# A change to a kernel

A Trainium2 kernel in Tile. Each change is traced through the code before it is run; then its result is given, and at the end why.

## The inputs

From the reference program:

~~~python
kernel_name = 'mk_seq_preln_d1_jaxref_r4_7d0c1f'
~~~

The reference program's inputs, by name, type and shape:

~~~text
L0_attn_dense: float32 [4, 1024, 256]
L0_attn_adj_rows: int32 [32768]
L0_attn_adj_cols: int32 [32768]
L0_attn_adj_vals: float32 [32768]
L0_attn_wq: float32 [256, 64]
L0_attn_wk: float32 [256, 64]
L0_attn_wv_w: float32 [256, 256]
L0_attn_wv_b: float32 [256]
L0_attn_qkv_w: float32 [256, 1536]
L0_attn_out_w: float32 [512, 256]
L0_attn_out_b: float32 [256]
L0_attn_conv_w: float32 [8, 1, 33, 1]
L0_ffn_Wr: float32 [8, 256]
L0_ffn_W1: float32 [8, 1024, 256]
L0_ffn_W2: float32 [8, 256, 1024]
L0_ffn_W3: float32 [8, 1024, 256]
~~~

## The kernel

This version passes the check below. Parts that the changes do not touch are left out, as marked.

~~~python
from contextlib import ExitStack, nullcontext
import concourse.bass as bass
import concourse.tile as tile
from concourse import bass_isa, mybir
from concourse._compat import with_exitstack
F32 = mybir.dt.float32
BF16 = mybir.dt.bfloat16
I32 = mybir.dt.int32
AF = mybir.ActivationFunctionType
ALU = mybir.AluOpType
AX = mybir.AxisListType
PSUM = bass.MemoryType.PSUM
DRAM = bass.MemoryType.DRAM
P = 128
B, N, D = 4, 1024, 256
NT = N // P
KD = D // P
H, DH, M = 8, 64, 64
NP = H // 2
GL = P // (N // M)
CK = 33
CW = P + CK - 1
E = 32768
EC = E // P
CC = 88
CD = 80
EG = 8
DQ = 64
PL = 2
REST = 8
KB = 22
NX, FF = 8, 1024
NF = FF // P
NR = NX - 1
REG = B * N
HP = P // 2
SP = 64
NQ = 14
NH = 2
S0 = 2 * NQ + NH
NS = S0 + 10
TAIL = (S0 + 4, S0 + 6)
ASIDE = S0 + 2
EMPTY = (NR * REG) // HP
ROWS = NR * REG + 8 * P
PINV = 6
EPS = 1e-5
# ... lines 48 to 68 left out
):
    nc = tc.nc
    mm = nc.tensor.matmul
    def pool(name, bufs=1, **kw):
        return tc.tile_pool(name=name, bufs=bufs, **kw)
# ... lines 74 to 78 left out
    xa = const.tile([P, NT, B, D], F32, name="xa")
# ... lines 80 to 85 left out
    zero = eb.tile([P, N // 2], F32, name="zero")
    nc.gpsimd.memset(zero, 0.0)
    tok_i = const.tile([P, NT * B], I32, name="tok_i")
    nc.gpsimd.iota(tok_i, pattern=[[P, NT], [N, B]], base=0, channel_multiplier=1)
    eps = const.tile([P, 1], F32, name="eps")
    nc.vector.memset(eps, EPS)
    root = const.tile([P, 1], F32, name="root")
    nc.scalar.activation(root, eps, AF.Sqrt)
    upto = eb.tile([P, EC], F32, name="upto")
    nc.vector.memset(upto, 1.0)
    ramp = eb.tile([P, EC], F32, name="ramp")
    nc.vector.tensor_tensor_scan(ramp, upto, upto, 0.0, ALU.mult, ALU.add)
    iota = const.tile([P, P], F32, name="iota")
    nc.vector.tensor_scalar(iota, ramp[:, 0:P], -1.0, None, ALU.add)
    own = const.tile([P, 1], F32, name="own")
    for q in range(0, P, 32):
        nc.vector.memset(own[q : q + 32], float(q))
    turn32 = eb.tile([P, 32], F32, name="turn32")
    nc.vector.transpose(turn32, iota[:, 0:32])
    nc.vector.tensor_tensor(own, own, turn32[:, 0:1], ALU.add)
    ident = const.tile([P, P], F32, name="ident")
    nc.vector.tensor_scalar(ident, iota, own, None, ALU.is_equal)
    slot = eb.tile([P, EC], I32, name="slot")
    nc.vector.tensor_scalar(slot, ramp, -1.0, float(EC + 64), ALU.mult, ALU.add)
    ones = const.tile([P, P], F32, name="ones")
    nc.gpsimd.memset(ones, 1.0)
    desc = const.tile([P, NX - 1], F32, name="desc")
    nc.vector.tensor_scalar(desc, iota[:, : NX - 1], -1.0, float(NX - 1), ALU.mult, ALU.add)
    identb = const.tile([P, P], BF16, name="identb")
    nc.scalar.copy(identb, ident)
    def norm_stats(xt, t, what, bs):
        B = bs.stop - bs.start
        what += str(bs.start)
        mv = main.tile([P, B, 2], F32, tag="mv", name=f"mv{what}{t}", bufs=2)
        for b in range(B):
            st = main.tile([P, 6], F32, tag="st", name=f"st{what}{t}_{b}", bufs=4)
            nc.vector.bn_stats(st, xt[:, bs.start + b, :])
            nc.vector.bn_aggr(mv[:, b, :], st)
        rstd = main.tile([P, B], F32, tag="rstd", name=f"rstd{what}{t}")
        nmr = main.tile([P, B], F32, tag="nmr", name=f"nmr{what}{t}")
        std = main.tile([P, B], F32, tag="std", name=f"std{what}{t}", bufs=2)
# ... lines 127 to 129 left out
        return rstd, nmr
    def evac(i, dst, src, scale=None):
        if i % 2:
            if scale is None:
                nc.scalar.copy(dst, src)
            else:
                nc.scalar.activation(dst, src, AF.Copy, scale=scale)
        elif scale is None:
            nc.vector.tensor_copy(dst, src)
        else:
            nc.vector.tensor_scalar_mul(dst, src, scale)
    scattered = []
    xg = const.tile([P, NT, D], F32, name="xg")
    a_d = [dram.tile([N * N, 1], F32, name=f"a_d{i}") for i in range(PL)]
    k_d = dram.tile([N, DQ], F32, name="k_d")
    y_d = dram.tile([B * N, D], F32, name="y_d")
    meta_d = dram.tile([ROWS, 4], F32, name="meta_d")
    conv_d = dram.tile([H, P * (CW + 1)], F32, name="conv_d")
    val_d = dram.tile([N, B, D], F32, name="val_d")
    edges_end = ctx.enter_context(ExitStack())
    ed = edges_end.enter_context(pool("edges"))
    row_lo = hw.tile([P, EC], BF16, name="row_lo")
    row_lo_x = hw.tile([P, EC, 16], BF16, name="row_lo_x")
    row_hi = hw.tile([P, EC], BF16, name="row_hi")
    last3 = hw.tile([P, 4, EC], BF16, name="last3")
    lasts = ed.tile([P, P], F32, name="lasts")
    lastv = ed.tile([P, NT], F32, name="lastv")
    ar = ed.tile([P, NT], F32, name="ar")
    good = ed.tile([P, NT], F32, name="good")
    qn = ed.tile([P, NT, DQ], F32, name="qn")
    kn = ed.tile([P, NT, DQ], F32, name="kn")
    qkT = ed.tile([P, N], F32, name="qkT")
    keys = [ed.tile([P, EC], F32, name=f"key{i}") for i in range(3)]
    packed = [ed.tile([P, CC], F32, name=f"packed{i}") for i in range(3)]
    cell = ed.tile([P, CD + 1], I32, name="cell")
    pval = ed.tile([P, CD + 1], F32, name="pval")
    most = ed.tile([P, 1], F32, name="most")
    over = ed.tile([P, 1], I32, name="over")
    one_lo = ed.tile([P, CC // 2, 64, 2], BF16, name="one_lo")
    one_hi = ed.tile([P, 16, CC], BF16, name="one_hi")
    def split3(dst, src, tmp):
        for i in range(3):
            nc.vector.tensor_copy(dst(i), src)
            if i < 2:
                nc.vector.tensor_tensor(tmp, src, dst(i), ALU.subtract)
                src = tmp
    def edge_keys(et, rows_i, cols_i, vals, slot):
        def wide(name, dt=F32):
            return et.tile([P, EC], dt, name=name, bufs=1)
# ... lines 179 to 195 left out
        n = et.tile([P, 1], F32, name="n")
# ... lines 197 to 218 left out
    def pick(keys, to, lo=0):
        for key, s in zip(keys, to):
            nc.vector.max(s, key[:, lo:])
            nc.vector.match_replace(key[:, lo:], s, key[:, lo:], 0.0)
    def value(val, picked, b):
        _, b1, b2 = (s.bitcast(I32) for s in picked)
        nc.vector.tensor_scalar(b, b1, 0xFFFF, 16, ALU.bitwise_and, ALU.logical_shift_left)
        nc.vector.tensor_scalar(val.bitcast(I32), b2, 0xFFFF, None, ALU.bitwise_and)
        nc.vector.tensor_tensor(val.bitcast(I32), val.bitcast(I32), b, ALU.bitwise_or)
    def edge_pack(et, cs):
        w = cs.stop - cs.start
        b = et.tile([P, w], I32, tag="pb", name=f"pb{cs.start}", bufs=2)
        none = et.tile([P, w], F32, tag="none", name=f"none{cs.start}", bufs=2)
        first = packed[0][:, cs]
        nc.vector.tensor_scalar(none, first, 0.0, float(N * N), ALU.is_equal, ALU.mult)
        nc.vector.tensor_scalar(b, first.bitcast(I32), N * N - 1, None, ALU.bitwise_and)
        nc.vector.tensor_tensor(cell[:, cs], b, none, ALU.add)
        value(pval[:, cs], [s[:, cs] for s in packed], b)
        scatter(range(cs.start, cs.stop))
    def scatter(cols):
        for i in cols:
# ... lines 240 to 245 left out
            if i and i % REST == 0:
                tc.add_manual_dep(
# ... lines 248 to 252 left out
    def edge_rest(et, ps):
        w = CC - CD
        def some(name, dt=F32, w=w):
            return et.tile([P, w], dt, name=name, bufs=1)
# ... lines 257 to 260 left out
        pt = ps.tile([P, 512], F32, tag="ps", name="prest")
# ... lines 262 to 267 left out
        oh = et.tile([P, P, w], BF16, tag="ohl", name="ohrest")
# ... lines 269 to 271 left out
        bi = et.tile([P, 7, w], I32, name="restb", bufs=1)
# ... lines 273 to 280 left out
        by = et.tile([P, 8, w], BF16, name="rest8", bufs=1)
# ... lines 282 to 300 left out
    def edge_hots(et):
        lo, hi = et.tile([P, CC], BF16, name="lo5"), et.tile([P, CC], BF16, name="hi5")
        b = et.tile([P, CC], I32, name="hb")
        none = et.tile([P, CC], F32, name="hnone")
# ... lines 305 to 323 left out
    def edge_last(et, ps, gs):
        for g in gs:
            cs = slice(g * 16, g * 16 + 16)
            oh = et.tile([P, 16, P], BF16, tag="ohl", name=f"ohl{g}")
# ... lines 328 to 334 left out
            hi = et.tile([P, NT, 16], BF16, tag="hil", name=f"hil{g}")
# ... lines 336 to 339 left out
            rt = et.tile([P, 4, NT, 16], BF16, tag="rtl", name=f"rtl{g}")
# ... lines 341 to 345 left out
            pb = ps.tile([P, 512], F32, tag="ps", name=f"pl3_{g}")
# ... lines 347 to 354 left out
    def dot(sp, dst, g):
        m = sp.tile([P, NT, DQ], F32, tag="m", name="m", bufs=1)
        nc.vector.tensor_tensor(m, g, qn, ALU.mult)
        nc.vector.tensor_reduce(dst, m, AX.X, ALU.add)
    def direct(sp, keys, name, acc, first, last):
        def some(what, dt=F32):
            return sp.tile([P, EG], dt, tag="d" + what, name=f"d{what}{name}")
# ... lines 362 to 366 left out
        kg = sp.tile([P, EG, DQ], F32, tag="kg", name=f"kg{name}", bufs=1)
# ... lines 368 to 377 left out
        oh = sp.tile([P, EG, P], F32, tag="oh", name=f"oh{name}", bufs=1)
# ... lines 379 to 383 left out
        hv = sp.tile([P, EG, NT], F32, tag="hv", name=f"hv{name}")
# ... lines 385 to 390 left out
        for i in range(EG):
            kv = sp.tile([P, NT, DQ], F32, tag="kv", name=f"kv{name}_{i}")
# ... lines 393 to 399 left out
    iotab = hw.tile([P, P], BF16, name="iotab")
    nc.vector.tensor_copy(iotab, iota)
    iota_x = ed.tile([P, P, 16], BF16, name="iota_x")
    nc.scalar.copy(iota_x, iota.unsqueeze(2).to_broadcast([P, P, 16]))
    alpha = const.tile([P, NT], F32, name="alpha")
    nalpha = const.tile([P, NT], F32, name="nalpha")
    val = [None] * NT
    def normed(enc, t):
        rstd, nmr = stats[t]
        for b in range(B):
            nc.scalar.activation(
                enc[:, b, :], x[t][:, b, :], AF.Identity, bias=nmr[:, b : b + 1],
                scale=rstd[:, b : b + 1],
            )
    def added(enc, t):
        nc.vector.tensor_tensor(
            enc, enc, xg[:, t, :].unsqueeze(1).to_broadcast([P, B, D]), ALU.add
        )
        nc.vector.scalar_tensor_tensor(x[t], enc, 2.0, x[t], ALU.mult, ALU.add)
    yT = [None] * NT
    def mixed(t, enc, tile_, ps, tag, beside=None):
        xt = x[t]
        sig, u, y = tile_("sig"), tile_("u"), tile_("enc")
        yt = late.tile([P, KD, B, P], F32, tag="T", name=f"yT{t}")
# ... lines 424 to 432 left out
        for i, bs in enumerate(halves):
# ... lines 434 to 442 left out
            def turn(i=i, bs=bs):
                pt = ps.tile([P, KD, 2, P], F32, tag=tag, name=f"pty{t}_{i}")
                for k in range(KD):
                    for b in range(2):
                        nc.tensor.transpose(
                            pt[:, k, b, :], y[:, bs.start + b, k * P : (k + 1) * P], ident
                        )
                evac(i, yt[:, :, bs, :], pt)
# ... lines 451 to 456 left out
    def turned(tt, xt, name, ps, tag, on=None):
        for k in range(KD):
            pt = ps.tile([P, B, P], F32, tag=tag, name=f"ptv{name}_{k}")
            for b in range(B):
                nc.tensor.transpose(pt[:, b, :], xt[:, b, k * P : (k + 1) * P], ident)
            evac(k if on is None else on, tt[:, k], pt)
        return tt
    def values(t, tt, ps, tag):
        vt = late.tile([P, B, D], F32, tag="T", name=f"val{t}")
        val[t] = vt
        pvs = []
        for b2 in range(2):
            pv = ps.tile([P, 2, D], F32, tag=tag, name=f"pval{t}_{b2}")
# ... lines 470 to 474 left out
        def bias():
            for b2 in range(2):
                nc.vector.tensor_tensor(
                    vt[:, 2 * b2 : 2 * b2 + 2, :], pvs[b2],
                    wvb.unsqueeze(1).to_broadcast([P, 2, D]), ALU.add
                )
        return bias
    with ExitStack() as at:
        wp = at.enter_context(pool("aw"))
# ... lines 484 to 488 left out
        rows_i = eb.tile([P, EC], I32, name="rows_i")
        cols_i = eb.tile([P, EC], I32, name="cols_i")
        vals = eb.tile([P, EC], F32, name="vals")
        for dst, src in ((rows_i, adj_rows), (cols_i, adj_cols), (vals, adj_vals)):
            nc.scalar.dma_start(out=dst, in_=src.rearrange("(p c) -> p c", c=EC))
        qkv_v = qkv_w.rearrange("(k p) f -> p k f", p=P)
        wqk8 = ap.tile([P, KD, 2 * H * DH], F32, name="wqk8", bufs=1)
# ... lines 496 to 503 left out
        wv8 = hw.tile([P, KD, H * DH], F32, name="wv8")
        nc.sync.dma_start(out=wv8, in_=qkv_v[:, :, 2 * H * DH :])
        d0T = wp.tile([P, KD, N], F32, name="d0T")
        band = wp.tile([P, H, CW], F32, name="band")
        wo = wp.tile([P, NP, D], F32, name="wo")
        nc.sync.dma_start(out=wo, in_=out_w.rearrange("(c p) d -> p c d", p=P))
        wqk = wp.tile([P, KD, P], F32, name="wqk")
        nc.sync.dma_start(out=wqk[:, :, 0:DQ], in_=wq.rearrange("(k p) d -> p k d", p=P))
        nc.sync.dma_start(out=wqk[:, :, DQ:], in_=wk.rearrange("(k p) d -> p k d", p=P))
        outb = wp.tile([P, D], F32, name="outb")
        nc.sync.dma_start(out=outb, in_=out_b.partition_broadcast(P))
        outbT = wp.tile([P, KD], F32, name="outbT")
        nc.sync.dma_start(out=outbT, in_=out_b.rearrange("(k p) -> p k", p=P))
        wv_sb = const.tile([P, KD, D], F32, name="wv_sb")
        nc.sync.dma_start(out=wv_sb, in_=wv_w.rearrange("(k p) d -> p k d", p=P))
        wvb = const.tile([P, D], F32, name="wvb")
        nc.sync.dma_start(out=wvb, in_=wv_b.partition_broadcast(P))
        wr_sb = const.tile([P, KD, 32], F32, name="wr_sb")
# ... lines 522 to 534 left out
        free = const.tile([P, ROWS // P // 8, 4], F32, name="free")
        nc.vector.memset(free, 0.0)
        nc.vector.memset(free[:, :, 1:2], float(1 << 20))
        for rows in meta_d.rearrange("(q p c) w -> q p c w", q=8, p=P):
            nc.sync.dma_start(out=rows, in_=free)
        near = ap.tile([P, 4, 32], F32, name="near", bufs=1)
        own_i = ap.tile([P, 1], I32, name="own_i", bufs=1)
        mark = ap.tile([P, 1], F32, name="mark", bufs=1)
# ... lines 543 to 549 left out
        L = N // M
        jbd = ap.tile([P, P], F32, name="jbd", bufs=1)
# ... lines 552 to 554 left out
        qbd = ap.tile([P, NP, B, P], F32, name="qbd", bufs=1)
        kbd = ap.tile([P, NP, P], F32, name="kbd", bufs=1)
        xbd = wp.tile([P, NP, P], F32, name="xbd")
# ... lines 558 to 562 left out
        for i in range(2):
            wt = ap.tile([P, NP, D], F32, name=f"wT{i}", bufs=1)
            wT.append(wt)
            for h2 in range(2):
                pt = ps.tile([P, 2, D], F32, tag="ps", name=f"ptw{i}_{h2}")
# ... lines 568 to 572 left out
        pool_x = psw.tile([P, B, D], F32, tag="wide", name="pool_x")
        pool_m = psz.tile([P, NP, P], F32, tag="pz", name="pool_m")[:, 0, 0:B]
        mva = ap.tile([P, B, NT, 2], F32, name="mva", bufs=1)
        rstda = const.tile([P, NT, B], F32, name="rstda")
        nmra = const.tile([P, NT, B], F32, name="nmra")
        stats = [(rstda[:, t], nmra[:, t]) for t in range(NT)]
        for b in range(B):
            for t in range(NT):
                st = main.tile([P, 6], F32, tag="st", name=f"sta{b}_{t}", bufs=4)
# ... lines 582 to 584 left out
            std = main.tile([P, NT], F32, tag="stda", name=f"stda{b}", bufs=2)
# ... lines 586 to 588 left out
            gw = ap.tile([P, 2, 4, 32], F32, tag="gw", name=f"gw{b}")
# ... lines 590 to 602 left out
        for t in range(NT):
            d0 = ap.tile([P, D], F32, tag="d0", name=f"d0_{t}")
# ... lines 605 to 607 left out
            pt = ps.tile([P, 512], F32, tag="ps", name=f"ptr{t}")[:, 0 : KD * P].rearrange(
# ... lines 609 to 613 left out
        mean_l = ap.tile([M, B], F32, name="mean_l", bufs=1)
        nc.vector.tensor_copy(mean_l, pool_m[0:M])
        pl_x = ap.tile([M, B, D], F32, name="pl_x", bufs=1)
        pT = ap.tile([P, KD, B, M], F32, name="pT", bufs=1)
        pt = ps.tile([P, KD, B, M], F32, tag="ps", name="ptl")
# ... lines 619 to 626 left out
        lane_i = wp.tile([P, 1], I32, name="lane_i")
        nc.vector.tensor_copy(lane_i, own)
        low = const.tile([P, P], F32, name="low")
# ... lines 630 to 637 left out
        def picks(gs):
            for g in gs:
                pick(keys, [s[:, g * 8 : g * 8 + 8] for s in packed], g * 8)
            if gs.start * 8 < CD:
                edge_pack(ed, slice(gs.start * 8, min(gs.stop * 8, CD)))
        picks(range(0, 1))
        picks(range(1, 2))
        klt = ap.tile([P, NP, B, M], F32, name="klt", bufs=1)
        for c in range(NP):
            pl = ps.tile([P, 2, B * M], F32, tag="ps", name=f"pl{c}")
# ... lines 648 to 659 left out
        a2 = ap.tile([P, B * NP, M], F32, name="a2", bufs=1)
        rsum = wp.tile([P, B * NP], F32, name="rsum")
        for h2 in range(2):
            pa2 = ps.tile([P, 8, M], F32, tag="ps", name=f"pa2_{h2}")
# ... lines 664 to 666 left out
            mx = ap.tile([P, 8], F32, tag="mx", name=f"mx2_{h2}")
# ... lines 668 to 671 left out
            sm = ap.tile([P, 8], F32, tag="sm", name=f"sm2_{h2}")
# ... lines 673 to 676 left out
        x2 = wp.tile([P, NP, M], F32, name="x2")
        nc.scalar.copy(x2, a2[:, 0:NP, :])
        g1 = hw.tile([P, KD, H * M], F32, name="g1")
        g3 = hw.tile([P, KD, H * M], F32, name="g3")
        for k in range(KD):
            for dst, wt, l, scale in ((g3, wT[1], qbd[:, :, 0, :], None), (g1, wT[0], kbd, DH ** -0.5)):
                pg = ps.tile([P, NP, P], F32, tag="ps", name="pg_lm")
# ... lines 684 to 687 left out
        woT = ap.tile([P, KD, H * DH], F32, name="woT", bufs=1)
        for k in range(KD):
            pt = ps.tile([P, NP, P], F32, tag="ps", name=f"pto{k}")
# ... lines 691 to 693 left out
        wox = wp.tile([P, NP, P], F32, name="wox")
        pw = ps.tile([P, NP, P], F32, tag="ps", name="pwox")
# ... lines 696 to 700 left out
        pw = ps.tile([P, NP, P], F32, tag="ps", name="pbqk")
# ... lines 702 to 704 left out
        bqk = wp.tile([P, 1], F32, name="bqk")
        nc.scalar.copy(bqk, pw[:, 0, 0:1])
        pcs = psw.tile([P, 2, 512], F32, tag="wide", name="pcs")
# ... lines 708 to 711 left out
        rc = wp.tile([P, 2], F32, name="rc")
        nc.vector.tensor_reduce(rc[:, 0:1], rsum, AX.X, ALU.max)
        nc.vector.tensor_reduce(rc[:, 1:2], pcs, AX.XY, ALU.max)
        rcx = ap.tile([P, 2, P], F32, name="rcx", bufs=1)
        nc.vector.tensor_copy(rcx, rc.unsqueeze(2).to_broadcast([P, 2, P]))
        prc = ps.tile([P, 512], F32, tag="ps", name="prc")[:, 0 : 2 * P].rearrange(
# ... lines 718 to 721 left out
        rcm = wp.tile([P, 2], F32, name="rcm")
        nc.vector.tensor_reduce(rcm, prc, AX.X, ALU.max)
        isc = wp.tile([P, 1], F32, name="isc")
# ... lines 725 to 729 left out
        a1T = ap.tile([P, NP, N], F32, name="a1T", bufs=1)
# ... lines 731 to 735 left out
        def fill():
            def turn(t, h):
                bs = range(max(2 * h, 1), 2 * h + 2)
                enc = fp.tile([P, 2, D], F32, tag="fe", name=f"fe{t}_{h}", bufs=1)
# ... lines 740 to 746 left out
                pt = ps.tile([P, 2, KD, P], F32, tag="ps", name=f"pft{t}_{h}")
# ... lines 748 to 750 left out
                ft = fp.tile([P, 2, KD, P], F32, tag="ft", name=f"ft{t}_{h}")
# ... lines 752 to 759 left out
            for i, (t, h) in enumerate(units):
                pv = ps.tile([P, 2, D], F32, tag="ps", name=f"pfv{t}_{h}")
# ... lines 762 to 765 left out
                vt = fp.tile([P, 2, D], F32, tag="fv", name=f"fv{t}_{h}")
# ... lines 767 to 774 left out
        def zt(tag, name):
            return zp.tile([P, NP, M], F32, tag=tag, name=name, bufs=2 if tag in ("za", "zT") else 1)
        def prod(name, lhsT, rhs):
            pz = psz.tile([P, 2, NP, M], F32, tag="pz", name=name)[:, 0]
            for c in range(NP):
                for j in range(2):
                    r = slice(64 * j, 64 * j + 64)
                    mm(pz[r, c, :], lhsT=lhsT[r, c, :], rhs=rhs[r, c, :], start=True, stop=True)
            return pz
        id2 = wp.tile([P, 1, M], F32, name="id2")
        id13 = wp.tile([P, M], F32, name="id13")
# ... lines 786 to 819 left out
        tok = const.tile([P, NT * B], F32, name="tok")
        nc.vector.tensor_copy(tok, tok_i)
        paired = const.tile([P, 1], F32, name="paired")
        nc.vector.tensor_scalar(paired, own, float(2 * NQ), None, ALU.is_lt)
        alone = const.tile([P, 1], F32, name="alone")
        nc.vector.tensor_scalar(alone, paired, -1.0, 1.0, ALU.mult, ALU.add)
        inside = const.tile([P, 1], F32, name="inside")
        nc.vector.scalar_tensor_tensor(inside, alone, -float(S0), own, ALU.mult, ALU.add)
        half_i = const.tile([P, 1], I32, name="half_i")
        nc.vector.tensor_scalar(half_i, lane_i, 1, None, ALU.arith_shift_right)
        which = const.tile([P, 1], F32, name="which")
# ... lines 831 to 833 left out
        tails = const.tile([P, 2], F32, name="tails")
        nc.vector.tensor_scalar(tails[:, 0:1], own, 2.0, -4.0 * NQ, ALU.mult, ALU.add)
        nc.vector.tensor_scalar(tails[:, 1:2], tails[:, 0:1], 1.0, None, ALU.add)
        halves = wp.tile([P, 2], F32, name="halves")
# ... lines 838 to 840 left out
        spread = wp.tile([64, 2, P], F32, name="spread")
# ... lines 842 to 847 left out
        lane = wp.tile([P, 1], F32, name="lane")
        nc.vector.tensor_copy(lane, lane_i)
        col2 = wp.tile([P, 2], F32, name="col2")
        nc.vector.tensor_scalar(col2, iota[:, 0:2], lane, None, ALU.is_equal)
        fan = wp.tile([P, 2, 64, 2], BF16, name="fan")
# ... lines 853 to 855 left out
        v = vp.tile([P, NT, H * DH], F32, name="v")
        for s in range(NT):
            pv = ps.tile([P, 512], F32, tag="ps", name=f"pv{s}")
# ... lines 859 to 863 left out
        def score(s):
            p1[s] = psz.tile([P, H, M], F32, tag="pz", name=f"p1_{s}")
            for k in range(KD):
                mm(p1[s].rearrange("p h m -> p (h m)"), lhsT=d0T[:, k, s * P : (s + 1) * P],
                   rhs=g1[:, k, :], start=(k == 0), stop=(k == KD - 1))
        def soft(s):
            mx = hp.tile([P, H], F32, tag="mx", name=f"mx1_{s}")
            nc.vector.tensor_reduce(mx, p1[s], AX.X, ALU.max, negate=True)
            a1 = hp.tile([P, H, M], F32, tag="a1", name=f"a1_{s}")
            sm = hp.tile([P, H], F32, tag="sm", name=f"sm1_{s}")
# ... lines 874 to 880 left out
            pt = ps.tile([P, NP, P], F32, tag="ps", name=f"pt1_{s}")
# ... lines 882 to 886 left out
        bbd = zp.tile([P, NP, M], F32, name="bbd", bufs=1)
        todo = {0: range(4, 6), 1: range(6, 9), 2: range(9, CC // 8)}
        score(0)
        for c in range(NP):
            p3 = psw.tile([P, N], F32, tag="wide", name=f"p3_{c}")
# ... lines 892 to 896 left out
            mx3 = hp.tile([P, 1], F32, tag="mx3", name=f"mx3_{c}")
            nc.vector.tensor_reduce(mx3, p3, AX.X, ALU.max, negate=True)
            e3 = hp.tile([P, N], F32, tag="e3", name=f"e3_{c}", bufs=1)
            s3 = hp.tile([P, 1], F32, tag="s3", name=f"s3_{c}")
# ... lines 901 to 904 left out
            e3T = hp.tile([P, NT, P], F32, tag="e3T", name=f"e3T{c}", bufs=1)
            for n2 in range(2):
                pt = ps.tile([P, 4, P], F32, tag="ps", name=f"pt3_{c}_{n2}")
# ... lines 908 to 913 left out
            pb = ps.tile([P, P], F32, tag="ps", name=f"pb{c}")
# ... lines 915 to 921 left out
            if c in todo:
                picks(todo[c])
                if todo[c].stop * 8 == CC:
                    edge_rest(hp, ps)
        heads.close()
        late = ctx.enter_context(pool("late", 8, side="right"))
        count = ExitStack()
        cp = count.enter_context(pool("count", 2, side="right"))
        pzb = prod("pzb", zT, bbd)
        zb = xbd
        nc.scalar.copy(zb[0:64, :, 0:64], pzb[0:64])
        ins = nc.vector.tensor_copy(zb[64:128, :, 64:128], pzb[64:128]).ins
        inv.close()
        with tc.issue_after(ins):
            edge_hots(ed)
        onesb = wp.tile([P, 1], BF16, name="onesb")
        nc.vector.memset(onesb, 1.0)
        cnt = psw.tile([P, 2, 512], F32, tag="wide", name="cnt")
        pce, pn = cnt[:, 0], cnt[:, 1]
        av = []
        def counted(cs):
            for c in cs:
                av.append(late.tile([P, N], F32, tag="T", name=f"av{c}"))
                for i in range(PL):
                    ac = cp.tile([P, N], F32, tag="ac", name=f"ac{c}_{i}") if i else av[c]
                    nc.sync.dma_start(out=ac, in_=a_v[i][:, c])
                    nz = cp.tile([P, NT, P], BF16, tag="nz", name=f"nz{c}_{i}", bufs=4)
                    nc.vector.tensor_scalar(
                        nz.rearrange("p t r -> p (t r)"), ac, 0.0, None, ALU.not_equal
                    )
                    for t in range(NT):
                        mm(pn[:, t : t + 1], lhsT=nz[:, t, :], rhs=onesb,
                           start=(c == 0 and i == 0 and t == 0),
                           stop=(c == NT - 1 and i == PL - 1 and t == NT - 1))
                nc.vector.tensor_tensor(av[c], av[c], ac, ALU.add)
        for n2 in range(2):
            lo, hi = n2 * 512, n2 * 512 + 512
            for c in range(NP):
                po = ps.tile([P, 512], F32, tag="ps", name=f"po{c}_{n2}")
                mm(po, lhsT=zb[:, c, :], rhs=a1T[:, c, lo:hi], start=True, stop=False)
                reach = []
                for s in range(NT):
                    o0 = s * P - CK // 2
                    a, b = max(o0, lo), min(o0 + CW, hi)
                    if a < b:
                        reach.append((s, a, b, a - o0))
# ... lines 968 to 975 left out
                if n > 1:
                    counted(range(n - 2, n - 1))
        conv.close()
        ep = at.enter_context(pool("edges2", 2))
        for i in range(CC):
            mm(pce[0:64, 0:16], lhsT=one_lo[:, i // 2, :, i % 2], rhs=one_hi[:, :, i],
               start=(i == 0), stop=(i == CC - 1))
        edges = wp.tile([64, NT, 2], F32, name="edges")
        nc.scalar.copy(edges.rearrange("p t h -> p (t h)"), pce[0:64, 0:16])
        pe = ps.tile([P, 512], F32, tag="ps", name="pe")
        for h in range(2):
            mm(pe[:, 0:NT], lhsT=spread[:, h, :], rhs=edges[:, :, h], start=(h == 0), stop=(h == 1))
        less = wp.tile([P, NT], F32, name="less")
        nc.scalar.copy(less, pe[:, 0:NT])
        counted(range(6, NT))
        count.close()
        nc.vector.tensor_tensor(less, less, pn[:, 0:NT], ALU.add)
        bad = wp.tile([P, NT], BF16, name="bad")
        nc.vector.tensor_scalar(bad, less, -0.5, None, ALU.is_lt)
        nc.vector.tensor_scalar(good, less, -0.5, None, ALU.is_gt)
        lo_t = ep.tile([P, CC // 2, P], BF16, name="lo_t", bufs=1)
        for g in range(0, CC // 2, 8):
            n = min(8, CC // 2 - g)
            pt = ps.tile([P, 8, P], BF16, tag="ps", name=f"plo{g}")
            for i in range(n):
# ... lines 1001 to 1004 left out
        ptab = ps.tile([P, 512], F32, tag="ps", name="ptab")[:, 0:16].rearrange(
            "p (t h) -> p t h", h=2
        )
        for h in range(2):
            mm(ptab[:, :, h], lhsT=fan[:, h].rearrange("p l c -> p (l c)"), rhs=bad,
               start=(h == 0), stop=(h == 1))
        table = ep.tile([P, 2, 16], BF16, name="table", bufs=1)
# ... lines 1012 to 1015 left out
        hit = ep.tile([P, CC], F32, name="hit", bufs=1)
        for g in range(0, CC, 32):
            n = min(32, CC - g)
            pk = ps.tile([P, 32, 16], F32, tag="ps", name=f"pk{g}")
            for i in range(0, n, 2):
# ... lines 1021 to 1023 left out
            hx = ep.tile([P, 32, 16], F32, tag="hx", name=f"hx{g}")
# ... lines 1025 to 1029 left out
        nbad = wp.tile([P, 1], F32, name="nbad")
        nc.vector.tensor_reduce(nbad, hit, AX.X, ALU.add)
        worst = wp.tile([P, 1], F32, name="worst")
# ... lines 1033 to 1035 left out
        taken = ep.tile([P, CC], I32, name="taken", bufs=1)
# ... lines 1037 to 1040 left out
        for n2 in range(2):
            cs = slice(n2 * 512, n2 * 512 + 512)
            pq = ps.tile([P, 512], F32, tag="ps", name=f"pqk{n2}")
# ... lines 1044 to 1048 left out
        for n2 in range(2):
            ts = slice(n2 * 4, n2 * 4 + 4)
            pt = ps.tile([P, 4, P], F32, tag="ps", name=f"ptq{n2}")
# ... lines 1052 to 1057 left out
        gq = ep.tile([P, 512], F32, name="gq", bufs=1)
        pg = ps.tile([P, 512], F32, tag="ps", name="pg")
# ... lines 1060 to 1068 left out
        pa = ps.tile([P, 512], F32, tag="ps", name="par")
# ... lines 1070 to 1072 left out
        nc.vector.tensor_tensor(
            ar.rearrange("p (n t) -> p n t", n=2),
            pa[:, 0:NT].rearrange("p (t n) -> p n t", n=2),
            good.rearrange("p (n t) -> p n t", n=2), ALU.mult,
        )
        beyond = nc.values_load(over[0:1, 0:1], min_val=0, max_val=EC)
        lastk = ep.tile([P, P], F32, name="lastk", bufs=1)
        nc.vector.tensor_copy(lastk, ident[:, P - 1 : P].to_broadcast([P, P]))
        pk = ps.tile([P, 512], F32, tag="ps", name="pkl")
        mm(pk[:, 0:DQ], lhsT=lastk, rhs=kn[:, NT - 1, :], start=True, stop=True)
        term = ed.tile([P, NT], F32, name="term")
        dot(ep, term, pk[:, 0:DQ].unsqueeze(1).to_broadcast([P, NT, DQ]))
        pt = ps.tile([P, 512], F32, tag="ps", name="plt")
# ... lines 1086 to 1090 left out
        pgb = psz.tile([P, NT, DQ], F32, tag="pz", name="pg_bad")
        direct(ep, packed, "", pgb, True, True)
        nc.vector.tensor_tensor(ar, ar, lastv, ALU.add)
        term = ed.tile([P, NT], F32, name="term2")
        dot(ep, term, pgb)
        nc.vector.tensor_tensor(ar, ar, term, ALU.add)
        enc0 = late.tile([P, B, D], F32, tag="T", name="enc0")
        normed(enc0, 0)
        tt0 = late.tile([P, KD, B, P], F32, tag="T", name="tt0")
        turned(tt0, enc0, "e0", ps, "ps", 1)
        add_bias = values(0, tt0, ps, "ps")
        def attended(ts):
            px = ps.tile([P, 2, D], F32, tag="ps", name=f"px{ts[0]}")
            for i, t in enumerate(ts):
                for c in range(NP):
                    mm(px[:, i, :], lhsT=a1T[:, c, t * P : (t + 1) * P], rhs=wo[:, c, :],
                       start=(c == 0), stop=(c == NP - 1))
            return px, ts
        def biased(px, ts):
            n = len(ts)
            nc.vector.tensor_tensor(
                xg[:, ts[0] : ts[0] + n, :], px[:, 0:n, :],
                outb.unsqueeze(1).to_broadcast([P, n, D]), ALU.add
            )
        first = attended([0])
        with tc.If(beyond > 0):
            pg = psz.tile([P, NT, DQ], F32, tag="pz", name="pg_more")
# ... lines 1118 to 1122 left out
        am = ed.tile([P, 1], F32, name="am")
        nc.vector.tensor_reduce(am, ar, AX.X, ALU.max)
        amx = ed.tile([P, 1], F32, name="amx")
        nc.gpsimd.partition_all_reduce(amx, am, P, bass_isa.ReduceOp.max)
        nc.vector.tensor_scalar_mul(amx, amx, -1.0)
        asum = ed.tile([P, 1], F32, name="asum")
        nc.scalar.activation(alpha, ar, AF.Exp, bias=amx, accum_out=asum)
        table = ed.tile([P, 1], F32, name="sigmoid")
        nc.scalar.activation(table, asum, AF.Sigmoid)
        pt = ps.tile([P, 512], F32, tag="ps", name="ptot")
        mm(pt[:, 0:1], lhsT=ones, rhs=asum, start=True, stop=True)
        rtot = ed.tile([P, 1], F32, name="rtot")
# ... lines 1135 to 1140 left out
        some = mixed(0, enc0, lambda what: late.tile([P, B, D], F32, tag="T", name=what + "0"),
# ... lines 1142 to 1149 left out
    pm = ctx.enter_context(pool("pm", 2, space=PSUM))
    latest = [None]
    def load_expert(e, name):
        return load_up(e, name) + (load_down(e, name),)
    def load_up(e, name):
        w1 = wpool.tile([P, KD, FF], F32, tag="w1", name=f"w1_{name}")
        w3 = wpool.tile([P, KD, FF], F32, tag="w3", name=f"w3_{name}")
        for dst, src in ((w1, w1_t), (w3, w3_t)):
            latest[0] = nc.sync.dma_start(
                out=dst, in_=src[e, :, :].rearrange("o (k p) f -> p (o k) f", p=P)
            ).ins
        return w1, w3
    def load_down(e, name):
        w2 = wpool.tile([P, NF, D], F32, tag="w2", name=f"w2_{name}")
        latest[0] = nc.sync.dma_start(
            out=w2, in_=w2_t[e, :, :].rearrange("o (f p) d -> p (o f) d", p=P)
        ).ins
        return w2
    e_d = dram.tile([B * N, D], F32, name="e_d")
    start = rc_.tile([P, NR], F32, name="start")
    nc.vector.tensor_scalar(start, iota[:, 0:NR], float(REG), None, ALU.mult)
    w_all = load_expert(slice(0, 1), "a")
    edges_end.close()
    hpool = ctx.enter_context(pool("h"))
    tp = ctx.enter_context(pool("t"))
    gates = [None] * NT
    run = [start]
    def place(t, sel, gate):
        seen = tp.tile([P, B + 1, NR], F32, tag="seen", name=f"seen{t}", bufs=2)
        pt = pm.tile([P, 512], F32, tag="pm", name=f"ppl{t}")
# ... lines 1180 to 1183 left out
        before = pt[:, 0:w].rearrange("p (b e) -> p b e", b=B)
# ... lines 1185 to 1188 left out
        nxt = main.tile([P, NR], F32, tag="run", name=f"run{t}", bufs=2)
        nc.vector.tensor_copy(nxt, seen[:, B, :])
        run.append(nxt)
        at = tp.tile([P, B, NR], F32, tag="at", name=f"at{t}", bufs=2)
        nc.vector.tensor_tensor(at, before, seen[:, 0:B, :], ALU.add)
        nc.vector.tensor_tensor(at, at, sel, ALU.mult)
        pf = tp.tile([P, B], F32, tag="pf", name=f"pf{t}", bufs=2)
        nc.vector.tensor_reduce(pf, at, AX.X, ALU.add)
        pos = tp.tile([P, B], I32, tag="pos", name=f"pos{t}", bufs=2)
        nc.vector.tensor_copy(pos, pf)
        info = tp.tile([P, B, 4], F32, tag="info", name=f"info{t}", bufs=2)
# ... lines 1200 to 1209 left out
    def mix(t):
        def tile_(what):
            return tp.tile([P, B, D], F32, tag=what, name=f"{what}{t}", bufs=2)
        enc = tile_("enc")
        normed(enc, t)
        val[t] = late.tile([P, B, D], F32, tag="T", name=f"val{t}")
        nc.sync.dma_start(out=val[t], in_=val_d[t * P : (t + 1) * P])
        added(enc, t)
        return mixed(t, enc, tile_, pm, "pm")
    def route(t):
        yt = yT[t]
        pl = pm.tile([P, 512], F32, tag="pm", name=f"plt{t}")
# ... lines 1222 to 1225 left out
        lg = tp.tile([P, P], F32, tag="lg", name=f"lg{t}", bufs=1)
# ... lines 1227 to 1229 left out
        def small(name, w):
            return tp.tile([P, B, w], F32, tag=name, name=f"{name}{t}")
        def bc(a, w):
            return a.to_broadcast([P, B, w])
# ... lines 1234 to 1251 left out
        g = main.tile([P, B, 1], F32, tag="gates", name=f"gates{t}")
# ... lines 1253 to 1255 left out
    def slots():
        def row(name, w=NR, dt=F32):
            return rc_.tile([P, w], dt, name=name)
        def before(name, count):
            upto, b = row(name + "i"), row(name + "o")
            nc.vector.tensor_tensor_scan(upto, ones[:, 0:NR], count, 0.0, ALU.mult, ALU.add)
            nc.vector.tensor_tensor(b, upto, count, ALU.subtract)
            return upto, b
# ... lines 1264 to 1290 left out
        wh, ins, st = row("wh", 1), row("ins", 1), row("st")
# ... lines 1292 to 1310 left out
        tt, toff = rc_.tile(shape, F32, name="tt"), row("toff")
# ... lines 1312 to 1336 left out
        mg = rc_.tile([SP, P, 4], F32, name="mg")
# ... lines 1338 to 1344 left out
        gs = rc_.tile([P, NQ, NR], F32, name="gs")
        es, ix, e1, et = row("es", NQ + NH + w), row("ix", w), row("e1", w), row("et", 2 * NH)
        nc.vector.tensor_scalar(ix, iota[:, 0:w], whole, -float(NH), ALU.add, ALU.add)
        for dst, idx, st in ((es[:, 0:NQ], iota[:, 0:NQ], qo), (e1, ix, ro),
                             (et, iota[:, 0 : 2 * NH], hu)):
# ... lines 1350 to 1369 left out
        def by_place():
            pt = pm.tile([P, 512], F32, tag="pm", name="pmg")
            for w in range(3):
                nc.tensor.transpose(pt[:, w * SP : (w + 1) * SP], mg[:, :, w], ident[0:SP, 0:SP])
            ids = rc_.tile([P, 2, SP], I32, name="ids")
            nc.vector.tensor_copy(ids.rearrange("p w s -> p (w s)"), pt[:, 0 : 2 * SP])
            gate = row("gate", SP)
            nc.scalar.copy(gate, pt[:, 2 * SP : 3 * SP])
            return ids, gate
        return tab, full, by_place
    def up(t, hs, fs):
        w1, w3, _ = w_all
        rhs = yT[t].rearrange("p k b n -> p k (b n)")
        for f in fs:
            pa = ph.tile([P, 512], F32, tag="ph", name=f"pa{t}_{f}")
            pb = ph.tile([P, 512], F32, tag="ph", name=f"pb{t}_{f}")
# ... lines 1386 to 1389 left out
            sa = tp.tile([P, 512], F32, tag="sa", name=f"sa{t}_{f}", bufs=3)
            nc.scalar.activation(sa, pa, AF.Silu)
            ht = hpool.tile([P, 512], F32, tag="h", name=f"h{t}_{f}", bufs=12)
            nc.vector.tensor_tensor(ht, sa, pb, ALU.mult)
            hs.append(ht)
    def down(t, hs, w2):
        for b in range(B):
            po = po_.tile([P, D], F32, tag="po", name=f"po{t}_{b}")
            for f in range(NF):
                mm(po, lhsT=hs[f][:, b * P : (b + 1) * P], rhs=w2[:, f, :],
                   start=(f == 0), stop=(f == NF - 1))
            nc.vector.scalar_tensor_tensor(
                x[t][:, b, :], po, gates[t][:, b, :], x[t][:, b, :], ALU.mult, ALU.add
            )
    def keep(t):
        nc.sync.dma_start(out=e_d.rearrange("(b t p) d -> p t b d", b=B, p=P)[:, t], in_=x[t])
    def slot_expert(u):
        with tc.issue_after(latest[0]) if latest[0] is not None else nullcontext():
            return bass.ds(nc.sync.value_load(tab[0:1, u : u + 1], min_val=1, max_val=NR), 1)
    def single(s):
        return NQ + 2 * NH + s - S0
    def slot_rows(s, what, src):
        ys = tp.tile([P, D], F32, tag=what, name=f"{what}{s}", bufs=4)
        nc.gpsimd.indirect_dma_start(
            out=ys, out_offset=None, in_=src,
            in_offset=bass.IndirectOffsetOnAxis(ap=ids[:, 0, s : s + 1], axis=0),
        )
        return ys
    def slot_yst(s):
        return tp.tile([P, KD, P], F32, tag="yst", name=f"yst{s}", bufs=2)
    def slot_in(s, ys, yst=None):
        pt = pm.tile([P, KD, P], F32, tag="pm", name=f"pys{s}")
        for k in range(KD):
            nc.tensor.transpose(pt[:, k, :], ys[:, k * P : (k + 1) * P], ident)
        yst = slot_yst(s) if yst is None else yst
        evac(s, yst, pt)
        return yst
    def slot_up(s, w, yst, half):
        w1, w3 = w
        fs = slice(half * 512, half * 512 + 512)
        pa = ph.tile([P, 512], F32, tag="ph", name=f"sa{s}_{half}")
        pb = ph.tile([P, 512], F32, tag="ph", name=f"sb{s}_{half}")
        for dst, wt in ((pa, w1), (pb, w3)):
            for k in range(KD):
                mm(dst, lhsT=yst[:, k, :], rhs=wt[:, k, fs], start=(k == 0), stop=(k == KD - 1))
        sa = tp.tile([P, 512], F32, tag="sa", name=f"ssa{s}_{half}", bufs=3)
        nc.scalar.activation(sa, pa, AF.Silu)
        h = hpool.tile([P, 512], F32, tag="h", name=f"sh{s}_{half}", bufs=12)
        nc.vector.tensor_tensor(h, sa, pb, ALU.mult)
        return h
    def slot_turn(s, h, half):
        pt = pm.tile([P, 512], F32, tag="pm", name=f"pht{s}_{half}")
        for i in range(4):
            nc.tensor.transpose(pt[:, i * P : (i + 1) * P], h[:, i * P : (i + 1) * P], ident)
        ht = hpool.tile([P, 512], F32, tag="h", name=f"sht{s}_{half}", bufs=12)
        evac(half, ht, pt)
        return ht
    def slot_down(s, w2, hts):
        po = po_.tile([P, D], F32, tag="po", name=f"spo{s}")
        for f in range(NF):
            i = f % 4
            mm(po, lhsT=hts[f // 4][:, i * P : (i + 1) * P], rhs=w2[:, f, :],
               start=(f == 0), stop=(f == NF - 1))
        slot_out(s, po)
    def slot_out(s, po):
        ot = tp.tile([P, D], F32, tag="ot", name=f"ot{s}", bufs=2)
        nc.vector.scalar_tensor_tensor(
            ot, po, gate[:, s : s + 1], sofar.pop(s), ALU.mult, ALU.add
        )
        nc.gpsimd.indirect_dma_start(
            out=out_rows, out_offset=bass.IndirectOffsetOnAxis(ap=ids[:, 1, s : s + 1], axis=0),
            in_=ot, in_offset=None, bounds_check=B * N - 1, oob_is_err=False,
        )
    def load_second(e, name):
        def part(src, v, i):
            t = late.tile([P, N], F32, tag="T", name=f"second{name}_{v}{i}")
            w = src[e, :, :].rearrange("o (k p) f -> p (o k) f", p=P)
            n = N // src.shape[2]
            nc.sync.dma_start(out=t.rearrange("p (k f) -> p k f", k=n), in_=w[:, i * n : i * n + n])
            return t
        return [[part(src, v, i) for i in range(2)] for v, src in enumerate((w1_t, w3_t, w2_t))]
    def halves_up(s, w, second, yst, half):
        fs = slice(half * 512, half * 512 + 512)
        pa = ph.tile([P, 512], F32, tag="ph", name=f"ha{s}_{half}")
        pb = ph.tile([P, 512], F32, tag="ph", name=f"hb{s}_{half}")
        for v, dst in enumerate((pa, pb)):
# ... lines 1476 to 1479 left out
        sa = tp.tile([P, 512], F32, tag="sa", name=f"hsa{s}_{half}", bufs=3)
        nc.scalar.activation(sa, pa, AF.Silu)
        h = hpool.tile([P, 512], F32, tag="h", name=f"hh{s}_{half}", bufs=12)
        nc.vector.tensor_tensor(h, sa, pb, ALU.mult)
        return h
    def halves_down(s, w2, second, hts):
        po = po_.tile([P, D], F32, tag="po", name=f"hpo{s}")
        for f in range(NF):
            i = f % 4
            for j, rhs in enumerate((w2[:, f, :], second[2][f // 4][:, i * D : i * D + D])):
                r = slice(HP * j, HP * j + HP)
                mm(po[r, :], lhsT=hts[f // 4][:, i * P + HP * j : i * P + HP * j + HP], rhs=rhs,
                   start=(f == 0), stop=(f == NF - 1))
        slot_out(s, po)
    def pair_in(u, ys):
        pt = pm.tile([P, KD, 2, P], F32, tag="pm", name=f"pyp{u}")
        for k in range(KD):
            for i in range(2):
                nc.tensor.transpose(pt[:, k, i, :], ys[i][:, k * P : (k + 1) * P], ident)
        yst = tp.tile([P, KD, 2, P], F32, tag="yst", name=f"ypt{u}", bufs=2)
        evac(u, yst, pt)
        return yst
    def pair_up(u, w, yst, js):
        hs = []
        for j in js:
            pa = ph.tile([P, 2, 2 * P], F32, tag="ph", name=f"qa{u}_{j}")
            pb = ph.tile([P, 2, 2 * P], F32, tag="ph", name=f"qb{u}_{j}")
# ... lines 1507 to 1513 left out
            sa = tp.tile([P, 2, 2 * P], F32, tag="sa", name=f"qs{u}_{j}", bufs=3)
            nc.scalar.activation(sa, pa, AF.Silu)
            h = hpool.tile([P, 2, 2 * P], F32, tag="h", name=f"qh{u}_{j}", bufs=12)
# ... lines 1517 to 1519 left out
    def pair_down(u, w2, hs):
        for i in range(2):
            po = po_.tile([P, D], F32, tag="po", name=f"qo{u}_{i}")
            for f in range(NF):
                mm(po, lhsT=hs[f // 2][:, f % 2, i * P : (i + 1) * P], rhs=w2[:, f, :],
                   start=(f == 0), stop=(f == NF - 1))
            slot_out(2 * u + i, po)
# ... lines 1527 to 1564 left out
    def spare(w, who):
        def load(e):
            for dst, src in zip(w, (w1_t, w3_t, w2_t)):
                nc.sync.dma_start(out=dst, in_=src[e, :, :].rearrange("o (k p) f -> p (o k) f", p=P))
        yst = slot_yst("spare")
        def run(ss):
            for s in ss:
                latest[0] = None
                load(slot_expert(single(s)))
                sofar[s] = slot_rows(s, "xs", e_d)
                slot_in(s, slot_rows(s, "ys", y_d), yst)
                hs = [slot_up(s, w[0:2], yst, half) for half in range(2)]
                slot_down(s, w[2], [slot_turn(s, h, half) for half, h in enumerate(hs)])
        with tc.If(used > TAIL[0] - S0):
            run(range(*TAIL))
            with tc.If(used > TAIL[1] - S0):
                run(range(TAIL[1], NS))
            load(who)
        latest[0] = None
    def run_pairs(yst):
        order = [(u, False) for u in range(NQ)]
        for i, at in enumerate((5, 11)):
# ... lines 1587 to 1595 left out
        for i, (s, own, _, both) in enumerate(units[:-1]):
            if i + 2 < len(units):
                for r in units[i + 2][1]:
                    if r not in rows:
                        rows[r] = slot_rows(r, "ys", y_d)
            for r in own:
                sofar[r] = slot_rows(r, "xs", e_d)
            nxt, of_nxt, entry, kind = units[i + 1]
            who = slot_expert(entry)
            w13[nxt] = load_up(who, f"s{nxt}")
            def down_nxt():
                if kind is not None:
                    w2s[nxt] = load_down(who, f"s{nxt}")
            if i == 0:
                down_nxt()
# ... lines 1611 to 1613 left out
            def into():
                ys = [rows.pop(r) for r in of_nxt]
                return pair_in(nxt, ys) if len(ys) == 2 else slot_in(nxt, ys[0])
            if both:
                h0 = halves_up(s, w13[s], second[s], yst, 0)
# ... lines 1619 to 1639 left out
    def run_slots(ss, yst, who, left=None):
        prev, end = None, ss.stop
        for s in ss:
            if s == ASIDE:
                prev[1].append(slot_turn(prev[0], prev[2], 1))
                slot_down(prev[0], w2s.pop(prev[0]), prev[1])
                prev = left = None
                w2s[s] = load_down(who, f"s{s}")
                spare(w13[s] + (w2s[s],), who)
            if s + 3 < end and s + 3 not in rows and not s < ASIDE < s + 3:
                rows[s + 3] = slot_rows(s + 3, "ys", y_d)
            sofar[s] = slot_rows(s, "xs", e_d)
            if s + 1 < end:
                nxt = slot_expert(single(s + 1))
                if s + 1 not in rows:
                    rows[s + 1] = slot_rows(s + 1, "ys", y_d)
                w13[s + 1] = load_up(nxt, f"s{s + 1}")
            if s not in w2s:
                w2s[s] = load_down(who, f"s{s}")
            h0 = slot_up(s, w13[s], yst, 0)
            if prev is not None:
                prev[1].append(slot_turn(prev[0], prev[2], 1))
            h1 = slot_up(s, w13.pop(s), yst, 1)
            t0 = slot_turn(s, h0, 0)
            if s + 1 < end:
                yst = slot_in(s + 1, rows.pop(s + 1))
                who = nxt
            if prev is not None:
                slot_down(prev[0], w2s.pop(prev[0]), prev[1])
            elif left is not None:
                left()
            prev = (s, [t0], h1)
        prev[1].append(slot_turn(prev[0], prev[2], 1))
        slot_down(prev[0], w2s.pop(prev[0]), prev[1])
    used = nc.values_load(full[0:1, 0:1], min_val=0, max_val=NS - S0)
    yst, who, left = run_pairs(pair_in(0, [rows.pop(0), rows.pop(1)]))
    run_slots(range(S0, TAIL[0]), yst, who, left)
def kernel(**inputs):
# ... lines 1678 to 1681 left out
    at, ff = "L0_attn_", "L0_ffn_"
    given = {
# ... lines 1684 to 1695 left out
        "wr_t": a[ff + "Wr"].T,
        "w1_t": a[ff + "W1"].transpose(0, 2, 1),
        "w2_t": a[ff + "W2"].transpose(0, 2, 1),
        "w3_t": a[ff + "W3"].transpose(0, 2, 1),
    }
    nc = bacc.Bacc("TRN2", target_bir_lowering=False, num_devices=1)
    arrays, args = {}, []
    for name, v in given.items():
        v = np.ascontiguousarray(v)
        arrays[f"in_{name}"] = v
        args.append(nc.dram_tensor(f"in_{name}", v.shape, mybir.dt.from_np(v.dtype), kind="ExternalInput").ap())
    args.append(nc.dram_tensor("out_0", (B, N, D), F32, kind="ExternalOutput").ap())
# ... lines 1708 to 1712 left out
~~~

## The check

Each version is built for the chip and then run in the instruction-level simulator with its race detector on. The run must end, and the outputs must be finite and agree with the reference within bounds. A version can fail by a data race, a semaphore race, a deadlock, NaN or inf, wrong values, a read of memory that it has not written, or a refusal by the build. The simulator fills memory that was never written with NaN and refuses most reads of bytes that still belong to an earlier tile. Tile gives a tile its slot at its first write; tiles of one tag take their slots in the order in which the code first writes them, while other ready work may be reordered; a deadlock over slots is found when the kernel is built. The race detector takes semaphore waits and drains, with what follows from them, as order. Queue order serves between TensorE's matmuls and transposes, except in the row-tile case below; on another engine it does not order a compute instruction's write after an earlier compute instruction's read, whatever the distance. It also counts as data races, when nothing orders them, two engines on one PSUM bank and 32-partition quadrant, reads included; two matmuls from different row tiles of one tiling mode into one bank and quadrant; and two Pool instructions in which different Q7 cores both read or both write the same 16 partitions, the cores being counted from each operand's start partition. A wait on an engine's compute instruction covers its earlier compute instructions. Most reads of SBUF or PSUM bytes last written under another tensor's name are refused, padding included.

## Change 1, to the kernel above

~~~diff
--- before.py
+++ after.py
@@ -1150,14 +1150,17 @@
     pm = ctx.enter_context(pool("pm", 2, space=PSUM))
     latest = [None]
     def load_expert(e, name):
-        return load_up(e, name) + (load_down(e, name),)
-    def load_up(e, name):
+        return load_up(e, name, 4) + (load_down(e, name),)
+    def load_up(e, name, parts=1):
         w1 = wpool.tile([P, KD, FF], F32, tag="w1", name=f"w1_{name}")
         w3 = wpool.tile([P, KD, FF], F32, tag="w3", name=f"w3_{name}")
-        for dst, src in ((w1, w1_t), (w3, w3_t)):
-            latest[0] = nc.sync.dma_start(
-                out=dst, in_=src[e, :, :].rearrange("o (k p) f -> p (o k) f", p=P)
-            ).ins
+        n = FF // parts
+        for i in range(0, FF, n):
+            for dst, src in ((w1, w1_t), (w3, w3_t)):
+                latest[0] = nc.sync.dma_start(
+                    out=dst[:, :, i : i + n],
+                    in_=src[e, :, i : i + n].rearrange("o (k p) f -> p (o k) f", p=P),
+                ).ins
         return w1, w3
     def load_down(e, name):
         w2 = wpool.tile([P, NF, D], F32, tag="w2", name=f"w2_{name}")
@@ -1645,6 +1648,9 @@
                 slot_down(prev[0], w2s.pop(prev[0]), prev[1])
                 prev = left = None
                 w2s[s] = load_down(who, f"s{s}")
+                for r in range(s + 1, min(s + 3, end)):
+                    if r not in rows:
+                        rows[r] = slot_rows(r, "ys", y_d)
                 spare(w13[s] + (w2s[s],), who)
             if s + 3 < end and s + 3 not in rows and not s < ASIDE < s + 3:
                 rows[s + 3] = slot_rows(s + 3, "ys", y_d)
~~~

### Trace

1. The diff, hunk by hunk.
- Hunk 1a: `load_expert` calls `load_up(e, name, 4)`; its printed caller is `w_all = load_expert(slice(0, 1), "a")`.
- Hunk 1b: `load_up` gains `parts`; the loads into tags "w1" and "w3" of `wpool` become column slices of width `n = FF // parts` on the sync queue; `latest[0]` takes the last one.
- Hunk 2: in `run_slots`, at `s == ASIDE`, gathers from `y_d` into tag "ys" (`bufs=4`, pool `tp`) for those of slots s+1 and s+2 that lie below `end` and are not yet in `rows` are issued on GpSimd before `spare(...)`. No PSUM tile is touched.

2. Split load, indices. `FF` = 1024 and parts = 4 give n = 256, i = 0, 256, 512, 768. The destination `dst[:, :, i:i+256]` has shape [128, 2, 256]. The source `src[e, :, i:i+256]` has shape [1, 256, 256], which "o (k p) f -> p (o k) f" turns into [128, 2, 256]. The four slices are disjoint and together cover columns 0..1023, the last ending at 1024. Both sides are fp32, so no cast is asked of the sync queue, and the runs are 1 KiB contiguous. In SBUF only dim 0 steps partitions.

3. Can `up` read `w_all` before all parts land? The readers (lines 1386 to 1389) are left out. The writes are traced `dma_start` calls on pool tiles, each recorded as a writer of its slice, so Tile's read-after-write waits cover all four. No semaphore is written by hand. The slot is taken at the first slice; tile sizes and counts are unchanged.

4. Callers with parts = 1: `range(0, 1024, 1024)` gives i = 0, the full slice, also with `bass.ds` for e. With four parts `latest[0]` ends as the w3 DMA and is then overwritten by `load_down`, as before. This hunk closes.

5. Constants for hunk 2. S0 = 2·14 + 2 = 30, NS = 40, TAIL = (34, 36), ASIDE = 32. `run_slots(range(30, 34), ...)` has end = 34.

6. The loop before the change, tag "ys".
- s = 30: `s + 3 < end` holds (33 < 34), but `s < ASIDE < s + 3` is 30 < 32 < 33, true, so slot 33 is not gathered. rows[31] is gathered if absent and popped by `slot_in(31, ...)`.
- s = 31: 34 < 34 fails. rows[32] is gathered if absent and popped by `slot_in(32, ...)`.
- s = 32: `spare` runs; afterwards rows[33] is gathered by `if s + 1 not in rows` and popped.
- s = 33: nothing gathered.
So no "ys" tile was live across `spare`, unless `run_pairs` left one; its lines 1587 to 1595 and 1619 to 1639 are left out.

7. The loop after the change. At s = 32: `range(33, min(35, 34))` is {33}. One gather, tile "ys33", is issued before `spare`; the later `if s + 1 not in rows` skips, and `slot_in(33, rows.pop(33))` reads it after the conditional block. The same rows are fetched with the same `ids[:, 0, 33:34]`.

8. Can the data differ for being fetched earlier? The source is `y_d`. Inside `spare` the printed DRAM writes go to `out_rows` only (`slot_out`); `y_d` and `ids` are only read. `y_d` was already complete for the gathers of slots 30 to 32. The writer of `y_d` is left out. Values are the same.

9. Slots of tag "ys" across the conditional. `spare` calls `slot_rows(s, "ys", y_d)` inside `tc.If`: s = 34, 35 in the outer block, s = 36..39 in the nested one, six tiles in all. "ys33" is written before the block and read after it, so it holds one of four slots throughout. A Tile `If` is scheduled as one unit, so "ys33" cannot be released inside it. Do the inner tiles need that slot?

10. Running the allocation with slots taken from the free pool at first write. At entry "ys31" and "ys32" have their readers (`slot_in` transposes) traced before the block, so three slots are free. ys34 takes one and is released once `slot_in(s, ..., yst)` has transposed it; ys35 takes another. In the nested block ys36..ys39 each need one slot and each is consumed by its own `slot_in` before the next one is needed for progress. One free slot would suffice; three exist. The reader of ys36 waits on `yst` and a "pm" slot, neither of which depends on anything after the block. No cycle forms.

11. Would the cycle form under a strict rotation of four? Order 33, 34, 35, 36, 37: ys37 would want the slot of ys33, whose reader comes after the block, and the build would deadlock. The stated rule is a slot at first write with first writes in code order, which does not fix the slot number. The printed code bears on this: `yst = slot_yst("spare")` and the `yst` of slot 32 share tag "yst" with `bufs=2`, and the one of slot 32 is live across the block. There, though, the inner tile is allocated once on purpose and passed in, which suggests that allocation inside the block with held slots is delicate. The guard `not s < ASIDE < s + 3` points the same way. How slots are handed out inside a nested `If` is not printed, and the Trainium skill does not say.

12. Neighbours on GpSimd. Before the new gather comes the scatter of `slot_out(31)` from `ot`; after it comes either the gather "xs34" in the block or "xs32" after it. All are DMAs on different tiles, and the gather of slot 33 moved ahead of the block and of "xs32". The Trainium skill, page "DMA: Bandwidth & Descriptors", states that DMAs through one queue are not ordered without the completion wait. The write into the recycled slot waits on the release of its earlier tile, and the read by `slot_in(33)` waits on the gather's completion.

13. Does that wait hold when the block is skipped? The increment for ys33 lies before the branch and runs on both paths; its waiter lies after. The w2 load `w2s[s] = load_down(who, ...)` is issued at the same place, but is rewritten inside, so it gives no direct proof. An unconditional producer with an unconditional consumer leaves the count the same on either path, provided the builder balances increments made inside the block, which the gathers inside `spare` already require.

14. Weighing. Hunk 1 closes on disjoint, complete slices. Hunk 2 has one possible fault, a slot deadlock on "ys" at build, certain only under rotation; step 10 finds three free slots against a need of one. The riskiest new access is the gather into "ys33" held across `tc.If`, closed by `bufs=4` in `slot_rows` together with the immediate `slot_in(s, slot_rows(s, "ys", y_d), yst)`. The forecast is a pass, with deadlock the next most likely.

Verdict before the run: it passes the check (chance of passing: 66 in 100).

### Result

The version deadlocked.

~~~text
DeadlockException: Deadlock detected!
Tile ys34_10005 (needed by I-9988, BassTileConditionalBlock from kernel.py::1581) is waiting for a slot of tag 'ys' of pool 't' (bufs=4); only 1 of that tag's slots is held (by ys33_9983), but this control-flow block can't start until as many are free as its body uses.
If the tiles on a line above must be live at the same time, raise bufs= for their tag or give some of them another tag.
  line 1714, in kernel: with tile.TileContext(nc) as tc:
~~~

## Trying a fix

The message says the outer `tc.If` in `spare` (line 1581) waits for "ys" slots: `ys33_9983` holds one of `bufs=4`, and the block starts only with as many free as its body uses. The body gathers slots 34 to 39, six "ys" tiles, so three free slots do not suffice. The added loop at `s == ASIDE` wrote ys33, whose reader `slot_in(33, ...)` follows the block: a cycle. Step 10 wrongly asked for one free slot. The early gather needs a tag unused inside the block. A fifth "ys" buffer might only raise the block's demand. Tag "T" of `late` costs no space: its last printed users, the `load_second` tiles, likely end before `left()` at s = 30. "xs" is gathered after `spare`, so it holds nothing.

~~~diff
--- before.py
+++ after.py
@@ -1412,6 +1412,9 @@
     def single(s):
         return NQ + 2 * NH + s - S0
-    def slot_rows(s, what, src):
-        ys = tp.tile([P, D], F32, tag=what, name=f"{what}{s}", bufs=4)
+    def slot_rows(s, what, src, early=False):
+        if early:
+            ys = late.tile([P, D], F32, tag="T", name=f"{what}{s}")
+        else:
+            ys = tp.tile([P, D], F32, tag=what, name=f"{what}{s}", bufs=4)
         nc.gpsimd.indirect_dma_start(
             out=ys, out_offset=None, in_=src,
@@ -1651,5 +1654,5 @@
                 for r in range(s + 1, min(s + 3, end)):
                     if r not in rows:
-                        rows[r] = slot_rows(r, "ys", y_d)
+                        rows[r] = slot_rows(r, "ys", y_d, True)
                 spare(w13[s] + (w2s[s],), who)
             if s + 3 < end and s + 3 not in rows and not s < ASIDE < s + 3:
~~~

With ys33 in tag "T", all four "ys" slots can be free when the block starts, and no printed line of the block takes a "T" slot. The tile is [P, D] in slots sized for [P, N], so the space total is unchanged. The risk is a "T" tile kept live by left-out lines, or a second fault in holding a gather across the conditional. Both look less likely than a pass. Chance of passing: 85 in 100.

The patched version passed the check.

The run confirms that the early gather of slot 33 can stay once its tile is in tag "T", and that enough "T" slots were free. The patch cures the fault; the patched version was not run on a chip. It gives up a "T" slot during the block. "needs a tag unused inside the block" is too strong: enough free slots decide. Six tiles do not ask for six slots: the kernel before the change passed with the same body and `bufs=4`, so the block asked for all four. "xs" is also gathered before `spare` and inside it, but the tiles of slots 30 and 31 are read by `slot_out` before the block. That the last use of "T" comes before s = 30 rests on left-out lines. Hunk 1 was not run alone.

## Why change 1 failed

The rule that decides comes from the message: for a tag of which none of the body's own tiles holds a slot yet, as with "ys" here, a conditional block starts only once as many slots are free as its body uses, so a tile of that tag held for a reader after the block counts against it from the outset. That nested blocks are included is inferred: the outer body alone gathers two "ys" tiles, for which three free slots would have been enough. Before the change the guard `not s < ASIDE < s + 3` put off the gather of slot 33 until `spare` had returned, so that tile took none of the slots.

On a chip. The build stops while the instructions are being ordered, so no program exists and nothing reaches a chip.

The trace in hindsight. Step 10 went wrong: "One free slot would suffice; three exist." The count of three was right. The step let the tiles inside a `tc.If` take slots one by one, although step 9 had called the block one unit.

Step 11 saw two of the signs, the guard and the `yst` passed in, and left them open. The guard withholds exactly the gather of slot 33, and `yst = slot_yst("spare")` is called once before the block and its tile passed in.

The rotation that step 11 raised as a supposition is not what the message reports: the wait is at block entry, for ys34, and not at ys37. Step 14's "certain only under rotation" falls with it. Step 14 is also false in calling the gather into ys33 closed by `bufs=4` and the immediate `slot_in`, which frees slots only once the block is running.

To carry over. When a prefetch is moved ahead of a `tc.If` and read after it, compare the slots of that tag that the whole body uses, nested blocks included, with `bufs` minus the slots held across the block. The body uses at most `bufs`, so the count of its tiles is only an upper bound. An existing guard that withholds that same prefetch counts against the change, unless the tile moves to a tag with slots to spare.
